# A change to a kernel

A Trainium2 kernel in raw Bass. Each change is traced through the code before it is run; then its result is given, and at the end why.

## The inputs

From the reference program:

~~~python
kernel_name = 'mk_macaron_d1_jaxref_r4_a1d12e'
_drawn_inputs = setup_inputs
def setup_inputs(seed: int=0):
    np.random.seed(seed)
    _w = jnp.asarray
    def _L0_attn_setup():
        import jax, jax.numpy as jnp
        import numpy as np
        D_MODEL = 512
        key = jax.random.key(seed)
        kx, kw, kb = jax.random.split(key, 3)
        B, T, D = (4, 1024, D_MODEL)
        x = jax.random.normal(kx, (B, T, D), dtype=jnp.float32)
        scale = 1.0 / np.sqrt(D)
        W = jax.random.uniform(kw, (D, 3 * D), dtype=jnp.float32, minval=-scale, maxval=scale)
        b = jax.random.uniform(kb, (3 * D,), dtype=jnp.float32, minval=-scale, maxval=scale)
        return {'x': x, 'W': W, 'b': b}
    _L0_attn_in = _L0_attn_setup()
    def _L0_ffn_setup():
        import jax, jax.numpy as jnp
        import numpy as np
        EPS = 1e-06
        Q_B = 128.0
        def layer_norm(x):
            mean = jnp.mean(x, axis=-1, keepdims=True)
            var = jnp.var(x, axis=-1, keepdims=True)
            return (x - mean) / jnp.sqrt(var + EPS)
        def absmax_quant(x):
            gamma = jnp.max(jnp.abs(x), axis=-1, keepdims=True)
            x_hat = jnp.clip(x * Q_B / gamma, -Q_B + EPS, Q_B - EPS)
            return x_hat * gamma / Q_B
        def ternarize_weights(w):
            gamma = jnp.mean(jnp.abs(w))
            return jnp.sign(jnp.round(w / (gamma + EPS))) * gamma
        def bitlinear(x, w):
            xn = layer_norm(x)
            x_hat = xn + jax.lax.stop_gradient(absmax_quant(xn) - xn)
            w_hat = w + jax.lax.stop_gradient(ternarize_weights(w) - w)
            return jnp.einsum('bsd,od->bso', x_hat, w_hat)
        key = jax.random.key(seed)
        k1, k2, k3 = jax.random.split(key, 3)
        B, S, D = (4, 512, 512)
        x = jax.random.normal(k1, (B, S, D), dtype=jnp.float32)
        w_fc = jax.random.normal(k2, (4 * D, D), dtype=jnp.float32) / np.sqrt(D)
        w_proj = jax.random.normal(k3, (D, 4 * D), dtype=jnp.float32) / np.sqrt(4 * D)
        return {'x': x, 'w_fc': w_fc, 'w_proj': w_proj}
    _L0_ffn_in = _L0_ffn_setup()
    _d = {'L0_attn_x': _L0_attn_in['x'], 'L0_attn_W': _L0_attn_in['W'], 'L0_attn_b': _L0_attn_in['b'], 'L0_ffn_w_fc': _L0_ffn_in['w_fc'], 'L0_ffn_w_proj': _L0_ffn_in['w_proj']}
    _x0 = _d['L0_attn_x']
    _d['L0_attn_x'] = jax.random.normal(jax.random.fold_in(jax.random.key(seed), 1), (2, 2048, 512), dtype=_x0.dtype)
    del _x0
    return _d
def setup_inputs(seed=0):
    import zlib
    import numpy as np
    out = dict(_drawn_inputs(seed))
    spreads = {}
    factors = {'L0_attn_b': 8.0}
    for name, (base, spread) in spreads.items():
        noise = np.random.default_rng([zlib.crc32(name.encode()), seed]).standard_normal(out[name].shape)
        drawn = base * np.exp(spread * noise) if base else spread * noise
        out[name] = jnp.asarray(drawn.astype(out[name].dtype))
    for name, factor in factors.items():
        out[name] = (out[name] * factor).astype(out[name].dtype)
    return out
~~~

## The kernel

This version passes the check below. Parts that the changes do not touch are left out, as marked.

~~~python
from contextlib import ExitStack
import concourse.bass as bass
from concourse import mybir
F32 = mybir.dt.float32
F16 = mybir.dt.float16
ALU = mybir.AluOpType
ACT = mybir.ActivationFunctionType
AX = mybir.AxisListType
P = 128
EPS_LN = 1e-5
EPS_BIT = 1e-6
XS = 2048.0
US = 1024.0
GS = 2.0 ** -5
TS = GS * US
def wait(eng, sem, value):
    if isinstance(value, int) and value <= 0:
        return
    eng.wait_ge(sem, value)
def macaron_kernel(nc, x, WT, W, b, wfT, wpT, out):
    NB, T, D = x.shape
    F = wfT.shape[1]
    DC = D // P
    FB = F // P
    SUB = 4
    TOK = SUB * P
    NT = NB * T // TOK
    TPB = T // TOK
    LAG = 4
    STEPS = FB
    NS = NT * SUB
# ... lines 32 to 36 left out
    W_v = W.rearrange("(c p) n -> p c n", p=P)
    b_v = b.rearrange("(c p) -> p c", p=P)
    with ExitStack() as ctx:
        def sb(name, shape, dt=F32):
            return ctx.enter_context(nc.sbuf_tensor(name, shape, dt))
        def sem(name):
            return ctx.enter_context(nc.semaphore(name))
        X = sb("X", [P, NS, D])
# ... lines 45 to 48 left out
        G2 = sb("G2", [P, LAG, 2, TOK], F16)
        U = sb("U", [P, 2, 2, DC, D], F16)
# ... lines 51 to 61 left out
        scratch = sb("scratch", [P, 10240])
        def region(a, n, dt=F32):
            r = scratch[:, a:a + n]
            return r.bitcast(dt) if dt != F32 else r
        hl = region(0, 2048, F16).rearrange("p (h s d) -> p h s d", h=2, s=SUB)
        hlA = region(2048, 2048, F16).rearrange("p (h s d) -> p h s d", h=2, s=SUB)
        hlQ = region(4096, 2048, F16).rearrange("p (h s d) -> p h s d", h=2, s=SUB)
        gf = region(6144, 1024).rearrange("p (r t) -> p r t", r=2)
        sq = region(7168, 1024).rearrange("p (r t) -> p r t", r=2)
        vb = region(8192, 1024).rearrange("p (r t) -> p r t", r=2)
        ub = region(9216, 1024).rearrange("p (r t) -> p r t", r=2)
        sums = region(0, 2048).rearrange("p (r t) -> p r t", r=4)
        more = region(8192, 1024).rearrange("p (r t) -> p r t", r=2)
        Wst = region(2048, 3072).rearrange("p (r j d) -> p r j d", r=2, j=3)
        GH = region(6144, 2048, F16).rearrange("p (h c d) -> p h c d", h=2, c=DC)
        term = [region(a, 512) for a in (5120, 5632, 9216)]
        wf_st = X[:, 4 * SUB:8 * SUB, :].rearrange("p (c s) d -> p c (s d)", c=DC)
        wp_st = [X[:, 2 * SUB:4 * SUB, :], region(2048, 4096).rearrange("p (c d) -> p c d", d=D)]
        WT_st = X[:, 4 * SUB:6 * SUB, :]
# ... lines 81 to 105 left out
        def bank(name):
            return ctx.enter_context(nc.psum_tensor(name, [P, 512], F32))
        H = [bank("H0"), bank("H1")]
        A = [bank(f"A{s}") for s in range(SUB)]
        S = [bank("S0"), bank("S1")]
        QB = S + H
# ... lines 112 to 126 left out
        ln_stat, ln_aggr, ln_pre, ln_pow, ln_r, ln_v, ln_hi, ln_lo = (
            {k: sem(f"{n}{k}") for k in "FAQ"} for n in
            ("ln_stat", "ln_aggr", "ln_pre", "ln_pow", "ln_r", "ln_v", "ln_hi", "ln_lo"))
        ln_mean = {k: sem(f"ln_mean{k}") for k in "FA"}
        t_ready, t_saved = sem("t_ready"), sem("t_saved")
# ... lines 132 to 136 left out
        gram_ready, gram_saved = sem("gram_ready"), sem("gram_saved")
        mu_saved = sem("mu_saved")
        qt_ready, qt_saved, q_ready, q_mul, q_add, q_saved = (
            sem(n) for n in ("qt_ready", "qt_saved", "q_ready", "q_mul", "q_add", "q_saved"))
        g_hi, g_lo, g_zero, gt_ready, gt_saved = (sem(n) for n in ("g_hi", "g_lo", "g_zero", "gt_ready", "gt_saved"))
        gu_ready, gu_saved, qd, red_ready, red_chain, s_pow, s_diag, s_row, s_saved = (
            sem(n) for n in ("gu_ready", "gu_saved", "quad_chain", "red_ready", "red_chain",
                             "s_pow", "s_diag", "s_row", "s_saved"))
        qt, red_saved = sem("quad_term"), sem("red_saved")
        thr_p, sc_chain, sc_one = sem("thr_p"), sem("sc_chain"), sem("sc_one")
        POST = 9
        RC = 15
        block = ctx.enter_context(nc.Block())
        @block.sync
        def _(sp):
            sp.dma_start(X[:, 0:SUB, :], x_v[:, 0:SUB, :]).then_inc(s_x[0], 16)
            for c in range(DC):
                sp.dma_start(wf_st[:, c, :], wf_v[:, c, :]).then_inc(s_wf[c], 16)
            for c in range(4):
                sp.dma_start(wp_st[c // 2][:, 4 * (c % 2):4 * (c % 2) + 4, :],
                             wp_v[:, 4 * c:4 * c + 4, :]).then_inc(s_wp[c], 16)
            with nc.allow_non_contiguous_dma(reason="the bias, one element per partition"):
                sp.dma_start(bcol[:], b_v).then_inc(s_b, 16)
            sp.dma_start(X[:, SUB:2 * SUB, :], x_v[:, SUB:2 * SUB, :]).then_inc(s_x[1], 16)
            sp.wait_ge(tern_f, 4)
            sp.dma_start(WT_st, WT_v[:, 0:8, :]).then_inc(s_WT, 16)
            sp.dma_start(W_st, W_v[:, :, 0:2 * D].rearrange("p c (j d) -> p c j d", j=2)).then_inc(s_W, 16)
            sp.wait_ge(tern_p, 4)
            for t in (2, 3):
                sp.dma_start(X[:, t * SUB:(t + 1) * SUB, :],
                             x_v[:, t * SUB:(t + 1) * SUB, :]).then_inc(s_x[t], 16)
            sp.wait_ge(ub_prod, 8)
            for t in range(4, NT):
                sp.dma_start(X[:, t * SUB:(t + 1) * SUB, :],
                             x_v[:, t * SUB:(t + 1) * SUB, :]).then_inc(s_x[t], 16)
            for o in range(NB):
                sp.wait_ge(gram_ready, DC * TPB * (o + 1))
                if o:
                    sp.wait_ge(qt_ready, SUB * 2)
                for c in range(DC):
                    if c >= 2:
                        sp.wait_ge(qd, 6 * (DC * o + c - 1))
                    sp.dma_start(Wst[:, c % 2], W_v[:, DC - 1 - c, :].rearrange("p (j d) -> p j d", j=3)
                                 ).then_inc(s_wst[c % 2], 16)
            with sp.Fori(0, NT - 1) as m:
                sp.wait_ge(x_sub, SUB * (m + NT + 1))
                sp.dma_start(out_v[:, bass.ts(m, SUB), :], X[:, bass.ts(m, SUB), :]).then_inc(out_stored, 16)
            for s in range(SUB):
                r = (NT - 1) * SUB + s
                sp.wait_ge(x_sub, SUB * (2 * NT - 1) + s + 1)
                sp.dma_start(out_v[:, r, :], X[:, r, :]).then_inc(out_stored, 16)
            sp.wait_ge(out_stored, 16 * (NT - 1 + SUB))
        @block.gpsimd
        def _(pool):
# ... lines 191 to 196 left out
            for m in (id32, id16):
                nc.gpsimd.affine_select(out=m[:], in_=m[:], compare_op=ALU.not_equal, fill=1.0, base=0,
                                        pattern=[[-1, P]], channel_multiplier=1).then_inc(const_ready, 1)
            def rsqrt(dst, src, pre, done, k, per=1):
                pool.wait_ge(pre, per * (k + 1))
                nc.gpsimd.tensor_tensor(dst[:], src[:], half[:], ALU.pow).then_inc(done, 1)
            def tile(n, gram, nxt):
                if gram:
                    rsqrt(pwA, veA, ln_pre["A"], ln_pow["A"], n - 1)
                if nxt:
                    rsqrt(pw, ve, ln_pre["F"], ln_pow["F"], n + 1)
                rsqrt(pwP, veP, post_pre, post_pow, n)
# ... lines 209 to 224 left out
        def _(pe):
# ... lines 226 to 232 left out
            def fc(n, b):
                B = FB * n + b
                wait(pe, gelu_done, B - 1)
                for c in range(DC):
                    for h in range(2):
                        last = nc.tensor.matmul(H[b % 2][:], wf[:, c, b * P:(b + 1) * P], xT[:, h, c, :],
                                                start=(c == 0 and h == 0), stop=(c == DC - 1 and h == 1))
                last.then_inc(h_ready, 1)
            def proj(n, b):
                pe.wait_ge(lo_done, FB * n + b + 1)
                if b == 0:
                    wait(pe, x_sub, SUB * n)
                for s in range(SUB):
                    for h in range(2):
                        last = nc.tensor.matmul(A[s][:], G2[:, b % LAG, h, s * P:(s + 1) * P], wp[:, b, :],
                                                start=(b == 0 and h == 0), stop=(b == FB - 1 and h == 1))
                    if b == FB - 1:
                        last.then_inc(p_sub, 1)
                if b < FB - 1:
                    last.then_inc(proj_done, 1)
            def gram(n, m):
                if m == 0:
                    pe.wait_ge(ln_lo["A"], SUB * n)
                if m < 2 and n_has_q[0]:
                    pe.wait_ge(q_mul, SUB * (n - (NT - 1)) + 3 + m)
                if m >= 2:
                    pe.wait_ge(gram_saved, DC * (n - 1) + m - 1)
                w = D - m * P
                g = S[m % 2]
                for s in range(SUB):
                    for i, (l, r) in enumerate(((0, 0), (0, 1), (1, 0))):
                        last = nc.tensor.matmul(g[:, 0:w], hlA[:, l, s, m * P:(m + 1) * P],
                                                hlA[:, r, s, m * P:D],
                                                start=(s == 0 and i == 0), stop=(s == SUB - 1 and i == 2))
                if m == DC - 1:
                    for c in range(DC):
                        for s in range(SUB):
                            for h in range(2):
                                last = nc.tensor.matmul(g[:, 256 + c:257 + c], hlA[:, h, s, c * P:(c + 1) * P],
                                                        ones16[:, 0:1], start=(s == 0 and h == 0),
                                                        stop=(s == SUB - 1 and h == 1))
                last.then_inc(gram_ready, 1)
            def q_transpose(n, s):
                m = n - (NT - 1)
                if s >= 2:
                    pe.wait_ge(q_mul, SUB * m + s - 1)
                transposes(s, m, hlQ, ln_lo["Q"], S[s % 2], qt_ready)
            def q_product(n, s):
                m = n - (NT - 1)
                pe.wait_ge(qt_saved, SUB * m + s + 1)
                for c in range(DC):
                    for i, (l, r) in enumerate(((0, 0), (0, 1), (1, 0))):
                        last = nc.tensor.matmul(S[s % 2][:], qT[:, s % 2, l, c, :], U[:, 0, r, c, :],
                                                start=(c == 0 and i == 0), stop=(c == DC - 1 and i == 2))
                last.then_inc(q_ready, 1)
            n_has_q = [False]
            def tile(n, with_gram, with_q, nxt, hooks=None):
                n_has_q[0] = with_q
                for b in range(LAG):
                    if b == 0:
                        pe.wait_ge(t_saved, SUB * (n + 1))
                    if hooks:
                        hooks(b)
                    fc(n, b)
                for b in range(LAG, STEPS):
                    if hooks:
                        hooks(b)
                    fc(n, b)
                    if hooks and (b - LAG) % 4 == 0:
                        pe.wait_ge(tern_p, (b - LAG) // 4 + 1)
                    proj(n, b - LAG)
                    if with_q:
                        for s in {4: (0, 1), 7: (2,), 8: (3,)}.get(b, ()):
                            q_transpose(n, s)
                        if b in (5, 6, 8, 9):
                            q_product(n, (5, 6, 8, 9).index(b))
                    if with_gram and 10 <= b < 14:
                        gram(n, b - 10)
                for i in range(SUB):
                    if nxt:
                        if i < 2:
                            if with_gram:
                                pe.wait_ge(gram_saved, DC * (n - 1) + 3 + i)
                            elif with_q:
                                pe.wait_ge(q_mul, SUB * (n - (NT - 1)) + 3 + i)
                            elif hooks:
                                pe.wait_ge(tsum_saved, 1)
                        elif i == 2:
                            pe.wait_ge(t_saved, SUB * (n + 1) + 1)
                        else:
                            pe.wait_ge(post_step, POST * n + 4)
                        transposes(i, n + 1, hl, ln_lo["F"], S[i % 2], t_ready)
                    if i == 2:
                        stats(n, nxt)
                    if hooks and i == 0:
                        pe.wait_ge(tern_p, 4)
                    proj(n, FB - LAG + i)
            def stats(n, nxt):
                pe.wait_ge(acc_done, FB * (n + 1))
                if nxt:
# ... lines 333 to 338 left out
            def quad(o, n):
                pe.wait_ge(g_lo, DC * (o + 1))
                pe.wait_ge(t_saved, SUB * (n + 2))
                for h in range(2):
                    ps = S[h][:].bitcast(F16)
                    k = 0
                    for i in range(DC - 1):
                        for j in range(i + 1, DC):
                            last = nc.tensor.transpose(ps[:, k * P:(k + 1) * P], GH[:, h, i, j * P:(j + 1) * P],
                                                       id16[:])
                            k += 1
                    last.then_inc(gt_ready, 1)
                for g in range(DC):
                    m = DC - 1 - g
                    if g == 1:
                        pe.wait_ge(gt_saved, 2 * (o + 1))
                    for j, r in ((1, 0), (0, 1)):
                        r += 2 if g % 2 == 0 else 0
                        if g >= 2:
                            pe.wait_ge(gu_saved, 2 * (DC * o + g - 2) + r % 2 + 1)
                        for c in reversed(range(DC)) if g else range(DC):
                            first_c = DC - 1 if g else 0
                            last_c = DC - 1 - first_c
                            for i, (l, h) in enumerate(((0, 0), (0, 1), (1, 0))):
                                last = nc.tensor.matmul(QB[r][:], GH[:, l, c, m * P:(m + 1) * P], U[:, j, h, c, :],
                                                        start=(c == first_c and i == 0),
                                                        stop=(c == last_c and i == 2))
                        last.then_inc(gu_ready, 1)
                pe.wait_ge(qd, 6 * DC * (o + 1))
                for r in range(6):
                    a = (sums[:, r, :] if r < 4 else more[:, r - 4, :])
                    for c in range(DC):
                        last = nc.tensor.matmul(S[0][:, DC * r + c:DC * r + c + 1], a[:, c * P:(c + 1) * P],
                                                ones32[:, 0:1], start=True, stop=True)
                last.then_inc(red_ready, 1)
            def rows(o, n):
                pe.wait_ge(t_saved, SUB * (n + 2))
                for j in range(2):
                    pe.wait_ge(s_diag, 2 * o + j + 1)
                    for c in range(DC):
                        last = nc.tensor.matmul(S[j][:, c * P:(c + 1) * P], ones32[:], diag[:, j, c, :],
                                                start=True, stop=True)
                    last.then_inc(s_row, 1)
            pe.wait_ge(const_ready, 7)
            for i in range(SUB):
                if i >= 2:
                    pe.wait_ge(t_saved, i - 1)
# ... lines 386 to 430 left out
        def _(act):
            def ln_wait(kind, k, half, before=None):
                if half:
                    act.wait_ge(ln_lo[kind], SUB * k + 2)
                else:
                    if kind == "F":
                        act.wait_ge(ln_r["F"], 4 * (k + 1))
                    elif kind == "A":
                        act.wait_ge(ln_r["A"], 2 * (k + 1))
                    if before:
                        act.wait_ge(*before)
            def ln_rows(kind, k, t, dst, half):
                for s in (2 * half, 2 * half + 1):
                    if kind == "F":
                        nb, r = nbF[:, s:s + 1], rf[:, s:s + 1]
                    else:
                        nb, r = nbA[:, bass.ds(SUB * t + s, 1)], rA[:, bass.ds(SUB * t + s, 1)]
                    nc.scalar.activation(vb[:, s % 2, :], X[:, SUB * t + s, :], ACT.Identity, bias=nb, scale=r
                                         ).then_inc(ln_v[kind], 1)
                for s in (2 * half, 2 * half + 1):
                    act.wait_ge(ln_v[kind], SUB * k + s + 1)
                    nc.scalar.activation(dst[:, 0, s, :], vb[:, s % 2, :], ACT.Copy).then_inc(ln_hi[kind], 1)
            def save_transposed(i, k, dst, ready, done):
                act.wait_ge(ready, SUB * k + i + 1)
                nc.scalar.activation(dst, S[i % 2][:].bitcast(F16).rearrange("p (h c t) -> p h c t", h=2, c=DC),
                                     ACT.Copy).then_inc(done, 1)
            def gelu(n, b):
                B = FB * n + b
                act.wait_ge(h_ready, B + 1)
                wait(act, acc_done, B - 1)
                nc.scalar.activation(gf[:, b % 2, :], H[b % 2][:], ACT.Gelu, scale=hscale[:, 0:1]
                                     ).then_inc(gelu_done, 1)
            def split(n, b, rows):
                B = FB * n + b
                act.wait_ge(gelu_done, B + 1)
                if b >= LAG:
                    act.wait_ge(proj_done, (FB - 1) * n + b - LAG + 1)
                else:
                    wait(act, p_sub, SUB * n)
                nc.scalar.activation(G2[:, b % LAG, 0, :], gf[:, b % 2, :], ACT.Copy, scale=kap[:, 0:1]
                                     ).then_inc(hi_done, 1)
                wait(act, acc_done, B - 1)
                if rows:
                    kind, k, t, dst, half, before = rows
                    ln_wait(kind, k, half, before)
                nc.scalar.activation(sq[:, b % 2, :], gf[:, b % 2, :], ACT.Square).then_inc(sq_done, 1)
            def tile(n, with_gram, with_q, nxt, hooks=None):
                m = n - (NT - 1)
                t = n + 1 - NT if with_q else n + 1
                a, f = (5, 13) if with_q else (4, 11)
                for b in range(STEPS + 1):
                    if b < STEPS:
                        gelu(n, b)
                    rows = []
                    if with_q and b in (1, 3):
                        rows = ["Q", m, m, hlQ, b // 2, (ln_lo["F"], SUB * (n + 1))]
                    if with_gram and b in (a, a + 2):
                        rows = ["A", n - 1, n - 1, hlA, (b - a) // 2,
                                (ln_lo["Q"], SUB * (m + 1)) if with_q else (ln_lo["F"], SUB * (n + 1))]
                    if nxt and b in (f, f + 2):
                        rows = ["F", n + 1, t, hl, (b - f) // 2,
                                (ln_lo["A"], SUB * n) if with_gram else (ln_lo["Q"], SUB * (m + 1)) if with_q
                                else (ln_lo["F"], SUB)]
                    if b:
                        split(n, b - 1, rows)
                    if rows:
                        ln_rows(*rows[:-1])
                    if hooks:
                        hooks(b)
                    if with_q:
                        for s in {5: (0, 1), 8: (2,), 9: (3,)}.get(b, ()):
                            act.wait_ge(qt_ready, SUB * m + s + 1)
                            if s >= 2:
                                act.wait_ge(q_ready, SUB * m + s - 1)
                            nc.scalar.activation(qT[:, s % 2], S[s % 2][:].bitcast(F16).rearrange(
                                "p (h c t) -> p h c t", h=2, c=DC), ACT.Copy).then_inc(qt_saved, 1)
                if nxt:
                    for i in range(SUB):
                        if i == 0:
                            act.wait_ge(h_ready, FB * (n + 1))
                        save_transposed(i, n + 1, xT[:, :, :, i * P:(i + 1) * P], t_ready, t_saved)
            act.wait_ge(s_x[0], 16)
            for j in range(2):
                ln_wait("F", 0, j)
                ln_rows("F", 0, 0, hl, j)
            for i in range(SUB):
# ... lines 517 to 542 left out
            def quad(o):
                act.wait_ge(gt_ready, 2 * o + 1)
                k = 0
                for i in range(DC - 1):
                    w = DC - 1 - i
                    last = nc.scalar.activation(
                        GH[:, 0, i + 1:DC, i * P:(i + 1) * P],
                        S[0][:].bitcast(F16)[:, k * P:(k + w) * P].rearrange("p (c d) -> p c d", c=w), ACT.Copy)
                    k += w
                last.then_inc(gt_saved, 1)
            quad(0)
            with act.Fori(TPB + 1, NT - 1) as n:
                tile(n, True, False, True)
            with act.Fori(NT - 1, NT + 1) as n:
                tile(n, True, True, True)
            quad(1)
            with act.Fori(NT + 1, NT + 3) as n:
                tile(n, False, True, True)
            with act.Fori(NT + 3, 2 * NT - 1) as n:
                tile(n, False, True, True)
            tile(2 * NT - 1, False, False, False)
        @block.vector
        def _(dve):
            V = nc.vector
            def ln_stats(kind, k, s, row):
                V.bn_stats((st if kind == "F" else stA)[:, s, :], X[:, row, :]).then_inc(ln_stat[kind], 1)
            def ln_var(kind, k, t):
                stats = st if kind == "F" else stA
                A0 = 5 * k
                dve.wait_ge(ln_stat[kind], SUB * (k + 1))
                V.tensor_tensor(msum[:], stats[:, :, 1], stats[:, :, 4], ALU.add).then_inc(ln_aggr[kind], 1)
                V.tensor_tensor(mdif[:], stats[:, :, 1], stats[:, :, 4], ALU.subtract).then_inc(ln_aggr[kind], 1)
                V.tensor_tensor(vsum[:], stats[:, :, 2], stats[:, :, 5], ALU.add).then_inc(ln_aggr[kind], 1)
                dve.wait_ge(ln_aggr[kind], A0 + 2)
                V.scalar_tensor_tensor(vdif[:], mdif[:], D / 4.0, mdif[:], ALU.mult, ALU.mult
                                       ).then_inc(ln_aggr[kind], 1)
                mean = mF[:] if kind == "F" else mA[:]
                V.tensor_scalar(mean, msum[:], 0.5, None, ALU.mult).then_inc(ln_mean[kind], 1)
                dve.wait_ge(ln_aggr[kind], A0 + 4)
                V.tensor_tensor(vtot[:], vsum[:], vdif[:], ALU.add).then_inc(ln_aggr[kind], 1)
                dve.wait_ge(ln_aggr[kind], A0 + 5)
                if kind == "A":
                    V.tensor_scalar(veA[:], vtot[:], 1.0 / D, EPS_LN, ALU.mult, ALU.add).then_inc(ln_pre["A"], 1)
                else:
                    V.tensor_scalar(ve[:], vtot[:], (1.0 + EPS_BIT) / D, EPS_LN * EPS_BIT, ALU.mult, ALU.add
                                    ).then_inc(ln_pre["F"], 1)
                    V.reciprocal(rz[:], vtot[:]).then_inc(ln_r["F"], 1)
            def ln_scale(kind, k, t):
                if kind == "A":
                    dve.wait_ge(ln_pow["A"], k + 1)
                    V.tensor_scalar(rA[:, bass.ts(t, SUB)], pwA[:], XS, None, ALU.mult).then_inc(ln_r["A"], 1)
                    dve.wait_ge(ln_r["A"], 2 * k + 1)
                    dve.wait_ge(ln_mean["A"], k + 1)
                    V.scalar_tensor_tensor(nbA[:, bass.ts(t, SUB)], mA[:], -1.0, rA[:, bass.ts(t, SUB)],
                                           ALU.mult, ALU.mult).then_inc(ln_r["A"], 1)
                else:
                    dve.wait_ge(ln_r["F"], 4 * k + 1)
                    V.tensor_tensor(zz[:], rz[:], vtot[:], ALU.mult).then_inc(ln_r["F"], 1)
                    dve.wait_ge(ln_r["F"], 4 * k + 2)
                    dve.wait_ge(ln_pow["F"], k + 1)
                    V.scalar_tensor_tensor(rf[:], pw[:], XS, zz[:], ALU.mult, ALU.mult).then_inc(ln_r["F"], 1)
                    dve.wait_ge(ln_r["F"], 4 * k + 3)
                    dve.wait_ge(ln_mean["F"], k + 1)
                    V.scalar_tensor_tensor(nbF[:], mF[:], -1.0, rf[:], ALU.mult, ALU.mult).then_inc(ln_r["F"], 1)
            def ln_low(kind, k, s, dst):
                dve.wait_ge(ln_hi[kind], SUB * k + s + 1)
                dve.wait_ge(ln_v[kind], SUB * k + s + 1)
                V.tensor_tensor(dst[:, 1, s, :], vb[:, s % 2, :], dst[:, 0, s, :], ALU.subtract
                                ).then_inc(ln_lo[kind], 1)
            def ln_lows(kind, k, half, dst):
                ln_low(kind, k, 2 * half, dst)
                ln_low(kind, k, 2 * half + 1, dst)
            def hidden(n, b):
                B = FB * n + b
                dve.wait_ge(hi_done, B + 1)
                V.scalar_tensor_tensor(G2[:, b % LAG, 1, :], gf[:, b % 2, :], kap[:, 0:1], G2[:, b % LAG, 0, :],
                                       ALU.mult, ALU.subtract).then_inc(lo_done, 1)
                if b == 0:
                    V.tensor_copy(acc1[:], gf[:, 0, :]).then_inc(acc_one, 1)
                else:
                    dve.wait_ge(acc_one, B)
                    V.tensor_tensor(acc1[:], acc1[:], gf[:, b % 2, :], ALU.add).then_inc(acc_one, 1)
                dve.wait_ge(sq_done, B + 1)
                if b == 0:
                    V.tensor_copy(acc2[:], sq[:, 0, :]).then_inc(acc_done, 1)
                else:
                    dve.wait_ge(acc_done, B)
                    V.tensor_tensor(acc2[:], acc2[:], sq[:, b % 2, :], ALU.add).then_inc(acc_done, 1)
# ... lines 631 to 648 left out
            def post_rows(n, t):
                dve.wait_ge(post_step, POST * n + 7)
                dve.wait_ge(post_pow, n + 1)
                V.scalar_tensor_tensor(cP[:], pwP[:], cs[:, 0:1], zP[:], ALU.mult, ALU.mult
                                       ).then_inc(post_step, 1)
                dve.wait_ge(post_step, POST * n + 8)
                V.tensor_tensor(nmc[:], negmk[:], cP[:], ALU.mult).then_inc(post_step, 1)
                dve.wait_ge(post_step, POST * (n + 1))
                for s in range(SUB):
                    row = SUB * t + s
                    V.scalar_tensor_tensor(X[:, row, :], Tsum[:], nmc[:, s:s + 1], X[:, row, :],
                                           ALU.mult, ALU.add).then_inc(x_pre, 1)
                for s in range(SUB):
                    row = SUB * t + s
                    dve.wait_ge(x_pre, SUB * n + s + 1)
                    dve.wait_ge(p_sub, SUB * n + s + 1)
                    V.scalar_tensor_tensor(X[:, row, :], A[s][:], cP[:, s:s + 1], X[:, row, :],
                                           ALU.mult, ALU.add).then_inc(x_sub, 1)
            def gram_add(n, m):
                dve.wait_ge(gram_ready, DC * (n - 1) + m + 1)
                w = D - m * P
                if m == DC - 1:
                    V.scalar_tensor_tensor(mu[:], S[m % 2][:, 256:256 + DC], TS / XS, mu[:],
                                           ALU.mult, ALU.add).then_inc(mu_saved, 1)
                V.scalar_tensor_tensor(Gacc[:, m, m * P:D], S[m % 2][:, 0:w], GS / XS / XS, Gacc[:, m, m * P:D],
                                       ALU.mult, ALU.add).then_inc(gram_saved, 1)
            def q_add_rows(n, s):
                m = n - (NT - 1)
                row = SUB * m + s
                k = SUB * m + s
                dve.wait_ge(q_ready, k + 1)
                if s >= 2:
                    dve.wait_ge(q_saved, k - 1)
                V.tensor_tensor(ub[:, s % 2, :], S[s % 2][:], Srow[:], ALU.mult).then_inc(q_mul, 1)
                V.tensor_tensor(X[:, row, :], X[:, row, :], Brow[:], ALU.add).then_inc(q_add, 1)
                dve.wait_ge(q_mul, k + 1)
                dve.wait_ge(q_add, k + 1)
                V.tensor_tensor(X[:, row, :], X[:, row, :], ub[:, s % 2, :], ALU.add).then_inc(q_saved, 1)
            def tile(n, with_gram, with_q, nxt, hooks=None):
                m = n - (NT - 1)
                t = n + 1 - NT if with_q else n + 1
                a, f = (5, 13) if with_q else (4, 11)
                if hooks is None:
                    post_rows(n - 1, n - 1 if with_gram else n - 1 - NT)
                for b in range(STEPS):
                    if with_gram and b == 0:
                        dve.wait_ge(x_sub, SUB * n)
                    if with_q and b in (7, 10):
                        dve.wait_ge(q_saved, SUB * m + (2 if b == 7 else 4))
                    hidden(n, b)
                    if hooks:
                        hooks(b)
                    if with_q:
                        if b in (1, 3):
                            ln_lows("Q", m, b // 2, hlQ)
                        if b in (5, 6, 8, 9):
                            q_add_rows(n, (5, 6, 8, 9).index(b))
                    if with_gram:
                        if b < 2:
                            for s in (2 * b, 2 * b + 1):
                                ln_stats("A", n - 1, s, SUB * (n - 1) + s)
                        if b == 1:
                            ln_var("A", n - 1, n - 1)
                        if b == 2:
                            ln_scale("A", n - 1, n - 1)
                        if b in (a, a + 2):
                            ln_lows("A", n - 1, (b - a) // 2, hlA)
                        if 10 <= b < 14:
                            gram_add(n, b - 10)
                    if nxt:
                        if b in ((7, 10) if with_q else (6, 8)):
                            for s in ((0, 1) if b < 8 else (2, 3)):
                                ln_stats("F", n + 1, s, SUB * t + s)
                        if b == (10 if with_q else 8):
                            ln_var("F", n + 1, t)
                        if b == f - 2:
                            ln_scale("F", n + 1, t)
                        if b in (f, f + 2):
                            ln_lows("F", n + 1, (b - f) // 2, hl)
                post_scalars(n)
# ... lines 729 to 853 left out
            def quad(o):
                dve.wait_ge(gram_saved, DC * TPB * (o + 1))
                for m in range(DC):
                    V.tensor_copy(GH[:, 0, m, m * P:D], Gacc[:, m, m * P:D]).then_inc(g_hi, 1)
                for m in range(DC):
                    dve.wait_ge(g_hi, DC * o + m + 1)
                    V.tensor_tensor(GH[:, 1, m, m * P:D], Gacc[:, m, m * P:D], GH[:, 0, m, m * P:D],
                                    ALU.subtract).then_inc(g_lo, 1)
                dve.wait_ge(gt_ready, 2 * (o + 1))
                k = 0
                for i in range(DC - 1):
                    w = DC - 1 - i
                    last = V.tensor_copy(GH[:, 1, i + 1:DC, i * P:(i + 1) * P],
                                         S[1][:].bitcast(F16)[:, k * P:(k + w) * P].rearrange("p (c d) -> p c d", c=w))
                    k += w
                last.then_inc(gt_saved, 1)
                for g in range(DC):
                    m = DC - 1 - g
                    r = 2 if g % 2 == 0 else 0
                    G0 = 6 * (DC * o + g)
                    dve.wait_ge(s_wst[g % 2], 16 * (2 * o + g // 2 + 1))
                    wq_, wk_, wv_ = (Wst[:, g % 2, j, :] for j in range(3))
                    for i, w in enumerate((wk_, wv_, wq_)):
                        dst = (sums[:, 3, :], more[:, 0, :], more[:, 1, :])[i]
                        if g == 0:
                            V.tensor_scalar(dst, w, mu[:, m:m + 1], None, ALU.mult).then_inc(qd, 1)
                        else:
                            V.scalar_tensor_tensor(dst, w, mu[:, m:m + 1], dst, ALU.mult, ALU.add
                                                   ).then_inc(qd, 1)
                    dve.wait_ge(gu_ready, 2 * (DC * o + g) + 1)
                    if g == 0:
                        V.tensor_tensor(sums[:, 0, :], QB[r][:], wk_, ALU.mult).then_inc(qd, 1)
                        V.tensor_tensor(sums[:, 1, :], QB[r][:], wv_, ALU.mult).then_inc(gu_saved, 1)
                        dve.wait_ge(gu_ready, 2 * (DC * o + g) + 2)
                        V.tensor_tensor(sums[:, 2, :], QB[r + 1][:], wq_, ALU.mult).then_inc(gu_saved, 1)
                        dve.wait_ge(gu_saved, 2 * DC * o + 2)
                        V.memset(pad[:, 0:1], 0.0).then_inc(qd, 1)
                        V.memset(pad[:, 1:2], 0.0).then_inc(qd, 1)
                    else:
                        dve.wait_ge(qd, G0)
                        V.tensor_tensor(term[0], QB[r][:], wk_, ALU.mult).then_inc(qt, 1)
                        V.tensor_tensor(term[1], QB[r][:], wv_, ALU.mult).then_inc(gu_saved, 1)
                        dve.wait_ge(qt, (DC - 1) * o + g)
                        V.tensor_tensor(sums[:, 0, :], sums[:, 0, :], term[0], ALU.add).then_inc(qd, 1)
                        dve.wait_ge(gu_ready, 2 * (DC * o + g) + 2)
                        V.tensor_tensor(term[2], QB[r + 1][:], wq_, ALU.mult).then_inc(gu_saved, 1)
                        dve.wait_ge(gu_saved, 2 * (DC * o + g) + 1)
                        V.tensor_tensor(sums[:, 1, :], sums[:, 1, :], term[1], ALU.add).then_inc(qd, 1)
                        dve.wait_ge(gu_saved, 2 * (DC * o + g) + 2)
                        V.tensor_tensor(sums[:, 2, :], sums[:, 2, :], term[2], ALU.add).then_inc(qd, 1)
                dve.wait_ge(qd, 6 * DC * (o + 1))
                V.memset(Gacc[:], 0.0).then_inc(g_zero, 1)
                V.memset(mu[:], 0.0).then_inc(g_zero, 1)
                dve.wait_ge(g_zero, 2 * (o + 2))
                dve.wait_ge(red_ready, o + 1)
                V.tensor_copy(red[:], S[0][:, 0:24]).then_inc(red_saved, 1)
            def quad_scale(o):
# ... lines 911 to 944 left out
                chain_v(V.tensor_tensor(sc2[:], kv[:], ip[:], ALU.mult))
                V.tensor_scalar(scol[:], sc2[:], 1.0 / (XS * US), None, ALU.mult).then_inc(sc_one, 1)
                V.tensor_tensor(bsc[:], sc2[:], n_q, ALU.mult).then_inc(sc_one, 1)
                dve.wait_ge(sc_one, 2 * (o + 1))
# ... lines 949 to 952 left out
            def quad_rows(o):
                for j, row in ((0, Srow), (1, Brow)):
                    dve.wait_ge(s_row, 2 * o + j + 1)
                    V.tensor_copy(row[:], S[j][:]).then_inc(s_saved, 1)
                dve.wait_ge(s_saved, 2 * (o + 1))
            quad(0)
            quad_scale(0)
            with dve.Fori(TPB + 1, NT - 1) as n:
                tile(n, True, False, True)
            quad_rows(0)
            with dve.Fori(NT - 1, NT + 1) as n:
                tile(n, True, True, True)
            quad(1)
            quad_scale(1)
            with dve.Fori(NT + 1, NT + 3) as n:
                tile(n, False, True, True)
            quad_rows(1)
            with dve.Fori(NT + 3, 2 * NT - 1) as n:
                tile(n, False, True, True)
            tile(2 * NT - 1, False, False, False)
            post_rows(2 * NT - 1, NT - 1)
def kernel(L0_attn_x, L0_attn_W, L0_attn_b, L0_ffn_w_fc, L0_ffn_w_proj):
    import numpy as np
    import concourse.bacc as bacc
    from concourse.bass_utils import run_bass_kernel_spmd as run
    nc = bacc.Bacc("TRN2", target_bir_lowering=False, num_devices=1)
    arrays = {
        "x": np.ascontiguousarray(L0_attn_x),
        "WT": np.ascontiguousarray(np.transpose(L0_attn_W)),
        "W": np.ascontiguousarray(L0_attn_W),
        "b": np.ascontiguousarray(L0_attn_b),
        "wfT": np.ascontiguousarray(np.transpose(L0_ffn_w_fc)),
        "wpT": np.ascontiguousarray(np.transpose(L0_ffn_w_proj)),
    }
    args = [nc.dram_tensor(n, a.shape, F32, kind="ExternalInput").ap() for n, a in arrays.items()]
    out = nc.dram_tensor("out", arrays["x"].shape, F32, kind="ExternalOutput").ap()
    macaron_kernel(nc, *args, out)
    return run(nc, [arrays], core_ids=[0]).results[0]["out"]
~~~

## The check

Each version is built for the chip and then run in the instruction-level simulator with its race detector on. The run must end, and the outputs must be finite and agree with the reference within bounds. A version can fail by a data race, a semaphore race, a deadlock, NaN or inf, wrong values, a read of memory that it has not written, or a refusal by the build. The simulator fills memory that was never written with NaN and refuses most reads of bytes that still belong to an earlier tile.

## Change 1, to the kernel above

~~~diff
--- before.py
+++ after.py
@@ -70,11 +70,11 @@
         sq = region(7168, 1024).rearrange("p (r t) -> p r t", r=2)
         vb = region(8192, 1024).rearrange("p (r t) -> p r t", r=2)
         ub = region(9216, 1024).rearrange("p (r t) -> p r t", r=2)
-        sums = region(0, 2048).rearrange("p (r t) -> p r t", r=4)
+        sums = G2[:].rearrange("p a h t -> p (a h t)").bitcast(F32).rearrange("p (r t) -> p r t", r=4)
         more = region(8192, 1024).rearrange("p (r t) -> p r t", r=2)
-        Wst = region(2048, 3072).rearrange("p (r j d) -> p r j d", r=2, j=3)
+        Wst = [region(a, 1536).rearrange("p (j d) -> p j d", j=3) for a in (2048, 0)]
         GH = region(6144, 2048, F16).rearrange("p (h c d) -> p h c d", h=2, c=DC)
-        term = [region(a, 512) for a in (5120, 5632, 9216)]
+        term = [region(a, 512) for a in (3584, 1536, 9216)]
         wf_st = X[:, 4 * SUB:8 * SUB, :].rearrange("p (c s) d -> p c (s d)", c=DC)
         wp_st = [X[:, 2 * SUB:4 * SUB, :], region(2048, 4096).rearrange("p (c d) -> p c d", d=D)]
         WT_st = X[:, 4 * SUB:6 * SUB, :]
@@ -170,13 +170,14 @@
                 sp.dma_start(X[:, t * SUB:(t + 1) * SUB, :],
                              x_v[:, t * SUB:(t + 1) * SUB, :]).then_inc(s_x[t], 16)
             for o in range(NB):
-                sp.wait_ge(gram_ready, DC * TPB * (o + 1))
-                if o:
-                    sp.wait_ge(qt_ready, SUB * 2)
                 for c in range(DC):
+                    if c == 0:
+                        sp.wait_ge(gram_ready, DC * TPB * (o + 1))
+                    if c == 1:
+                        sp.wait_ge(t_ready, SUB * (TPB * (o + 1) + 2))
                     if c >= 2:
                         sp.wait_ge(qd, 6 * (DC * o + c - 1))
-                    sp.dma_start(Wst[:, c % 2], W_v[:, DC - 1 - c, :].rearrange("p (j d) -> p j d", j=3)
+                    sp.dma_start(Wst[c % 2], W_v[:, DC - 1 - c, :].rearrange("p (j d) -> p j d", j=3)
                                  ).then_inc(s_wst[c % 2], 16)
             with sp.Fori(0, NT - 1) as m:
                 sp.wait_ge(x_sub, SUB * (m + NT + 1))
@@ -294,6 +295,11 @@
                     if hooks:
                         hooks(b)
                     fc(n, b)
+                    if with_q and b == 0:
+                        q_transpose(n, 0)
+                        q_transpose(n, 1)
+                    if with_q and b >= 2:
+                        q_product(n, b - 2)
                 for b in range(LAG, STEPS):
                     if hooks:
                         hooks(b)
@@ -302,10 +308,10 @@
                         pe.wait_ge(tern_p, (b - LAG) // 4 + 1)
                     proj(n, b - LAG)
                     if with_q:
-                        for s in {4: (0, 1), 7: (2,), 8: (3,)}.get(b, ()):
-                            q_transpose(n, s)
-                        if b in (5, 6, 8, 9):
-                            q_product(n, (5, 6, 8, 9).index(b))
+                        if b in (5, 6):
+                            q_transpose(n, b - 3)
+                        if b in (7, 8):
+                            q_product(n, b - 5)
                     if with_gram and 10 <= b < 14:
                         gram(n, b - 10)
                 for i in range(SUB):
@@ -440,16 +446,17 @@
                     if before:
                         act.wait_ge(*before)
             def ln_rows(kind, k, t, dst, half):
+                buf = ub if kind == "Q" else vb
                 for s in (2 * half, 2 * half + 1):
                     if kind == "F":
                         nb, r = nbF[:, s:s + 1], rf[:, s:s + 1]
                     else:
                         nb, r = nbA[:, bass.ds(SUB * t + s, 1)], rA[:, bass.ds(SUB * t + s, 1)]
-                    nc.scalar.activation(vb[:, s % 2, :], X[:, SUB * t + s, :], ACT.Identity, bias=nb, scale=r
+                    nc.scalar.activation(buf[:, s % 2, :], X[:, SUB * t + s, :], ACT.Identity, bias=nb, scale=r
                                          ).then_inc(ln_v[kind], 1)
                 for s in (2 * half, 2 * half + 1):
                     act.wait_ge(ln_v[kind], SUB * k + s + 1)
-                    nc.scalar.activation(dst[:, 0, s, :], vb[:, s % 2, :], ACT.Copy).then_inc(ln_hi[kind], 1)
+                    nc.scalar.activation(dst[:, 0, s, :], buf[:, s % 2, :], ACT.Copy).then_inc(ln_hi[kind], 1)
             def save_transposed(i, k, dst, ready, done):
                 act.wait_ge(ready, SUB * k + i + 1)
                 nc.scalar.activation(dst, S[i % 2][:].bitcast(F16).rearrange("p (h c t) -> p h c t", h=2, c=DC),
@@ -474,23 +481,21 @@
                     kind, k, t, dst, half, before = rows
                     ln_wait(kind, k, half, before)
                 nc.scalar.activation(sq[:, b % 2, :], gf[:, b % 2, :], ACT.Square).then_inc(sq_done, 1)
-            def tile(n, with_gram, with_q, nxt, hooks=None):
+            def tile(n, with_gram, with_q, nxt, hooks=None, next_q=True):
                 m = n - (NT - 1)
                 t = n + 1 - NT if with_q else n + 1
-                a, f = (5, 13) if with_q else (4, 11)
+                f = 12 if with_q else 11
                 for b in range(STEPS + 1):
                     if b < STEPS:
                         gelu(n, b)
                     rows = []
-                    if with_q and b in (1, 3):
-                        rows = ["Q", m, m, hlQ, b // 2, (ln_lo["F"], SUB * (n + 1))]
-                    if with_gram and b in (a, a + 2):
-                        rows = ["A", n - 1, n - 1, hlA, (b - a) // 2,
-                                (ln_lo["Q"], SUB * (m + 1)) if with_q else (ln_lo["F"], SUB * (n + 1))]
+                    if with_q and next_q and b in (11, 13):
+                        rows = ["Q", m + 1, m + 1, hlQ, (b - 11) // 2, (q_saved, SUB * (m + 1))]
+                    if with_gram and b in (4, 6):
+                        rows = ["A", n - 1, n - 1, hlA, (b - 4) // 2, (ln_lo["F"], SUB * (n + 1))]
                     if nxt and b in (f, f + 2):
                         rows = ["F", n + 1, t, hl, (b - f) // 2,
-                                (ln_lo["A"], SUB * n) if with_gram else (ln_lo["Q"], SUB * (m + 1)) if with_q
-                                else (ln_lo["F"], SUB)]
+                                (ln_lo["A"], SUB * n) if with_gram else (ln_lo["F"], SUB * (n + 1))]
                     if b:
                         split(n, b - 1, rows)
                     if rows:
@@ -498,7 +503,7 @@
                     if hooks:
                         hooks(b)
                     if with_q:
-                        for s in {5: (0, 1), 8: (2,), 9: (3,)}.get(b, ()):
+                        for s in {1: (0, 1), 6: (2,), 7: (3,)}.get(b, ()):
                             act.wait_ge(qt_ready, SUB * m + s + 1)
                             if s >= 2:
                                 act.wait_ge(q_ready, SUB * m + s - 1)
@@ -553,13 +558,17 @@
             quad(0)
             with act.Fori(TPB + 1, NT - 1) as n:
                 tile(n, True, False, True)
+            for j in range(2):
+                ln_wait("Q", 0, j)
+                ln_rows("Q", 0, 0, hlQ, j)
             with act.Fori(NT - 1, NT + 1) as n:
                 tile(n, True, True, True)
             quad(1)
             with act.Fori(NT + 1, NT + 3) as n:
                 tile(n, False, True, True)
-            with act.Fori(NT + 3, 2 * NT - 1) as n:
+            with act.Fori(NT + 3, 2 * NT - 2) as n:
                 tile(n, False, True, True)
+            tile(2 * NT - 2, False, True, True, next_q=False)
             tile(2 * NT - 1, False, False, False)
         @block.vector
         def _(dve):
@@ -605,9 +614,10 @@
                     dve.wait_ge(ln_mean["F"], k + 1)
                     V.scalar_tensor_tensor(nbF[:], mF[:], -1.0, rf[:], ALU.mult, ALU.mult).then_inc(ln_r["F"], 1)
             def ln_low(kind, k, s, dst):
+                buf = ub if kind == "Q" else vb
                 dve.wait_ge(ln_hi[kind], SUB * k + s + 1)
                 dve.wait_ge(ln_v[kind], SUB * k + s + 1)
-                V.tensor_tensor(dst[:, 1, s, :], vb[:, s % 2, :], dst[:, 0, s, :], ALU.subtract
+                V.tensor_tensor(dst[:, 1, s, :], buf[:, s % 2, :], dst[:, 0, s, :], ALU.subtract
                                 ).then_inc(ln_lo[kind], 1)
             def ln_lows(kind, k, half, dst):
                 ln_low(kind, k, 2 * half, dst)
@@ -684,25 +694,25 @@
                 dve.wait_ge(q_mul, k + 1)
                 dve.wait_ge(q_add, k + 1)
                 V.tensor_tensor(X[:, row, :], X[:, row, :], ub[:, s % 2, :], ALU.add).then_inc(q_saved, 1)
-            def tile(n, with_gram, with_q, nxt, hooks=None):
+            def tile(n, with_gram, with_q, nxt, hooks=None, next_q=True):
                 m = n - (NT - 1)
                 t = n + 1 - NT if with_q else n + 1
-                a, f = (5, 13) if with_q else (4, 11)
+                f = 12 if with_q else 11
                 if hooks is None:
                     post_rows(n - 1, n - 1 if with_gram else n - 1 - NT)
                 for b in range(STEPS):
                     if with_gram and b == 0:
                         dve.wait_ge(x_sub, SUB * n)
-                    if with_q and b in (7, 10):
-                        dve.wait_ge(q_saved, SUB * m + (2 if b == 7 else 4))
+                    if with_q and b in (5, 9):
+                        dve.wait_ge(q_saved, SUB * m + (2 if b == 5 else 4))
                     hidden(n, b)
                     if hooks:
                         hooks(b)
                     if with_q:
-                        if b in (1, 3):
-                            ln_lows("Q", m, b // 2, hlQ)
-                        if b in (5, 6, 8, 9):
-                            q_add_rows(n, (5, 6, 8, 9).index(b))
+                        if next_q and b in (11, 13):
+                            ln_lows("Q", m + 1, (b - 11) // 2, hlQ)
+                        if b in (2, 3, 7, 8):
+                            q_add_rows(n, (2, 3, 7, 8).index(b))
                     if with_gram:
                         if b < 2:
                             for s in (2 * b, 2 * b + 1):
@@ -711,15 +721,16 @@
                             ln_var("A", n - 1, n - 1)
                         if b == 2:
                             ln_scale("A", n - 1, n - 1)
-                        if b in (a, a + 2):
-                            ln_lows("A", n - 1, (b - a) // 2, hlA)
+                        if b in (4, 6):
+                            ln_lows("A", n - 1, (b - 4) // 2, hlA)
                         if 10 <= b < 14:
                             gram_add(n, b - 10)
                     if nxt:
-                        if b in ((7, 10) if with_q else (6, 8)):
-                            for s in ((0, 1) if b < 8 else (2, 3)):
+                        s01, s23 = (5, 9) if with_q else (7, 8)
+                        if b in (s01, s23):
+                            for s in ((0, 1) if b == s01 else (2, 3)):
                                 ln_stats("F", n + 1, s, SUB * t + s)
-                        if b == (10 if with_q else 8):
+                        if b == s23:
                             ln_var("F", n + 1, t)
                         if b == f - 2:
                             ln_scale("F", n + 1, t)
@@ -872,7 +883,7 @@
                     r = 2 if g % 2 == 0 else 0
                     G0 = 6 * (DC * o + g)
                     dve.wait_ge(s_wst[g % 2], 16 * (2 * o + g // 2 + 1))
-                    wq_, wk_, wv_ = (Wst[:, g % 2, j, :] for j in range(3))
+                    wq_, wk_, wv_ = (Wst[g % 2][:, j, :] for j in range(3))
                     for i, w in enumerate((wk_, wv_, wq_)):
                         dst = (sums[:, 3, :], more[:, 0, :], more[:, 1, :])[i]
                         if g == 0:
@@ -959,6 +970,8 @@
             quad_scale(0)
             with dve.Fori(TPB + 1, NT - 1) as n:
                 tile(n, True, False, True)
+            ln_lows("Q", 0, 0, hlQ)
+            ln_lows("Q", 0, 1, hlQ)
             quad_rows(0)
             with dve.Fori(NT - 1, NT + 1) as n:
                 tile(n, True, True, True)
@@ -967,8 +980,9 @@
             with dve.Fori(NT + 1, NT + 3) as n:
                 tile(n, False, True, True)
             quad_rows(1)
-            with dve.Fori(NT + 3, 2 * NT - 1) as n:
+            with dve.Fori(NT + 3, 2 * NT - 2) as n:
                 tile(n, False, True, True)
+            tile(2 * NT - 2, False, True, True, next_q=False)
             tile(2 * NT - 1, False, False, False)
             post_rows(2 * NT - 1, NT - 1)
 def kernel(L0_attn_x, L0_attn_W, L0_attn_b, L0_ffn_w_fc, L0_ffn_w_proj):
~~~

### Trace

**Step 1, the hunks in order.**
- Views: `sums` moves from scratch 0..2047 to all of `G2`. `Wst` becomes two regions, 2048..3583 and 0..1535. `term` moves to 3584, 1536 and 9216.
- SP: the `Wst` loads wait on `gram_ready` (c=0) and `t_ready` (c=1); the `qt_ready` wait goes.
- PE tile: q_transpose 0 and 1 go from b=4 to b=0, products 0 and 1 to b=2 and 3, transposes 2 and 3 to b=5 and 6, products 2 and 3 to b=7 and 8. Banks S0 and S1.
- ACT: the Q rows use `ub` in place of `vb` and are made one tile ahead (b=11, 13). The A and F steps and the qT saves shift, and a Q prologue stands before tile 7.
- DVE: lows, stats and q_add_rows shift to match. The Fori is split for `next_q=False`, and `Wst[g % 2]` is indexed as a list.

Constants: NT=8, TPB=4, DC=4, FB=16, SUB=4.

**Step 2, `sums` on `G2`.** `G2` holds 4·2·512 = 4096 fp16, that is 2048 fp32, so the 4×512 shape fits. Can DVE overwrite G2 while proj still reads it? DVE first does `dve.wait_ge(gt_ready, 2 * (o + 1))`, and those transposes follow proj in PE order. The Trainium skill (TensorE) says matmuls complete in program order, so this holds. The next writer is ACT's split in the following tile, behind `h_ready` of an fc that follows the reduction matmuls on PE. Those matmuls waited for `qd`. Ordered on both sides.

**Step 3, `Wst` and `term`.** Wst[0] and term[0] lie in hlA. `gram_ready` 16 and 32 mean that grams 0..3 and 0..7 have been read. Wst[1] and term[1] lie in hl (0..2047). The `t_ready` wait is 24 for o=0 and 40 for o=1. Tile n's tail brings the count to 4(n+2), so tile 4 gives 24 and tile 8 gives 40. That closes the load of c=1. Loads c=2 and 3 wait for 6 `qd` per group, and each group does make 6 increments. term[1] is written after `gt_ready`, hence after PE's `t_saved` wait. hlQ (4096..6143) is no longer overlapped, so the removed `qt_ready` wait is not missed.

**Step 4, Q rows in `ub`.** At tile 7, b=11, ACT waits `(q_saved, SUB * (m + 1))` = 4, so all ub reads of m=0 are done. hlQ was last read by transpose 3 at b=6, and ACT waited for its `qt_ready` at b=7. The prologue writes ub after quad(0)'s term[2]; tile 5's `h_ready` comes after PE's `qd` wait. rA for m+1=1 was written in tile 2, and for m+1=7 in tile 8, before tile 13 makes those rows. Each m from 0 to 7 gets four `ln_lo["Q"]`: the prologue and then tiles 7..13. The counts agree.

**Step 5, does the new schedule stop?** At b=2 DVE waits `q_ready` 1, from PE b=2. That product needs `qt_saved` 1, from ACT b=1, which needs PE b=0. PE b=5 needs `q_mul` 1, from DVE b=2. ACT b=6 needs `qt_ready` 3 and `q_ready` 1, both available. PE b=7 needs `qt_saved` 3. DVE's b=9 wait on `q_saved` 4 comes after its adds at b=7 and 8. In the prologue, ACT's second half waits `ln_lo["Q"]` 2, which DVE gives after post_scalars(6); the transposed saves ACT owes PE come earlier on ACT. No cycle appears. The body of post_scalars is left out.

**Step 6, F and A rows in `vb`.** In a gram tile, A at b=4 waits ln_lo F of 4(n+1), and F waits ln_lo A of 4n. Without gram, F at b=12 waits the previous F lows. The Q rows at 11 and 13 use another buffer. F stats at 5 and 9 follow `q_saved` 2 and 4. The shift to 7 and 8 in plain tiles keeps ln_var after all four rows. Fine.

**Step 7, bank S0 and S1 at the early transposes.** What did the old position order? At b=4, `proj(n, 0)` preceded the transposes with `pe.wait_ge(lo_done, FB * n + b + 1)`, which needs DVE's hidden(n,0), and so everything DVE issues before it. At b=0 that is gone. What remains is `t_saved`, fc's `gelu_done`, and the `ln_lo["Q"]` wait inside transposes (body left out).

Ordinary boundary: S holds the transposes saved by ACT, and `pe.wait_ge(t_saved, SUB * (n + 1))` covers them; stats' bank was freed by the `post_step` wait. Closed.

Boundary after quad(1), into tile 9: PE's last quad work writes `S[0][:, DC * r + c:...]` and raises `red_ready`. DVE then does `V.tensor_copy(red[:], S[0][:, 0:24]).then_inc(red_saved, 1)`. On PE, tile 9 needs `t_saved` 40, already met since quad itself waited for it, and fc(9,0) needs `gelu_done` 143, an ACT count of tile 8. Then q_transpose(9,0) writes S[0]: s=0 has no `q_mul` wait, and `ln_lo["Q"]` for m=2 was raised in tile 8, before DVE entered quad(1). No printed wait puts DVE's copy before this write.

**Step 8, the same at rows.** `rows` fills S[0] and S[1] and raises `s_row`. DVE's `quad_rows` copies them, `V.tensor_copy(row[:], S[j][:]).then_inc(s_saved, 1)`, and only DVE is shown waiting on `s_saved`. Before tile 7, `ln_lows("Q", 0, ...)` is issued ahead of quad_rows(0), so ln_lo Q reaching 4 says nothing of the copies. Then fc(7,0) (`gelu_done` 111) and transposes 0 and 1 write S[0] and S[1] with the Srow and Brow copies unordered. Before tile 11, ln_lo Q for m=4 comes from tile 10, also earlier than quad_rows(1).

The fc's eight matmuls probably give DVE time, so values may survive, but that is timing and not an order. The Trainium skill (PSUM) states that a TensorE write against a VectorE read in one bank and quadrant is a collision that the hardware does not arbitrate.

PE's main sequence (lines 386 to 430) is left out. A wait there on `s_saved` and `red_saved` would close both cases. The old schedule did not need one, since lo_done supplied the order, and the diff adds none.

**Step 9, weighing.** The buffer moves and counts close. The open place is PE's early q_transpose into S0 and S1 against DVE's copies of the rows (tile 7, met first; tile 11) and of `red` (tile 9). On the printed lines nothing orders them, so the race detector should report a PSUM conflict. The doubt lies in the unseen PE main lines. The forecast is a data race.

Verdict before the run: it fails with a data race (chance of passing: 35 in 100).

### Result

The version failed with a data race.

~~~text
PsumBankConflict: PSUM bank conflict (core 0): DVE READ(S0) and the earlier PE WRITE(S0) both use PSUM bank 6, partitions 0-31, and nothing orders them: the earlier instruction is PE instruction #2766 and engine DVE is only synchronized with PE instructions through #2746.
Prior Instruction I-1836 :  PE Matmult out=[dt.float16@S0_set+896:[[1024, 128], [1, 128]]] in=[dt.float16@id16_set:[[128, 128], [1, 128]], dt.float16@scratch_set+10624:[[20480, 128], [1, 128]]] start_tensor_calc=True stop_tensor_calc=True is_transpose=True tile_size=(128, 128) tile_position=(0, 0)  update:S[qt_ready]++1
Current Instruction I-7476 : DVE TensorCopy wait:S[s_row]>=1 out=[dt.float32@Srow_set:[[512, 128], [1, 512]]] in=[dt.float32@S0_set:[[512, 128], [1, 512]]]  update:S[s_saved]++1
~~~

## Trying a fix

Step 8 found it: DVE's quad_rows(0) copy of S0, waiting s_row 1, against PE's #2766, the last q_transpose(7, 0) write with qt_ready. PE must wait for s_saved after rows and, for step 7's same slip, for red_saved after quad.

~~~diff
--- before.py
+++ after.py
@@ -378,4 +378,5 @@
                                                 ones32[:, 0:1], start=True, stop=True)
                 last.then_inc(red_ready, 1)
+                pe.wait_ge(red_saved, o + 1)
             def rows(o, n):
                 pe.wait_ge(t_saved, SUB * (n + 2))
@@ -386,4 +387,5 @@
                                                 start=True, stop=True)
                     last.then_inc(s_row, 1)
+                pe.wait_ge(s_saved, 2 * (o + 1))
             pe.wait_ge(const_ready, 7)
             for i in range(SUB):
~~~

Both waits stand before any later PE write to S0 or S1. DVE adds two s_saved per quad_rows and one red_saved per quad, so the counts are 2, 4 and 1, 2. The copies need nothing that PE issues after these waits, so no cycle is expected. The risk is an unseen call site of rows or quad, or a second conflict that this first one hid; a pass is more likely. Chance of passing: 82 in 100.

The patched version passed the check.

The run confirms the two waits together; neither was tested alone, and the patched version was not run on a chip. The patch cures the fault: PE cannot write S0 or S1 before DVE's copies are complete. It gives up overlap, since `fc(7, 0)` now waits as well, though a wait before `q_transpose(n, 0)` would do. After `quad(0)` the `red_saved` wait is likely spare: `proj`'s `lo_done` precedes the first printed S0 write.

## Why change 1 failed

The deciding rule is the message's: two engines on one PSUM bank and the same partitions, here 0-31, need an order between them. The passing kernel had at least two. `proj(n, 0)` waited for `lo_done`, raised by DVE after `quad_rows(0)`, and the Q lows for m=0 ran inside tile 7, after the copies. A chip is exposed too: by the Trainium skill (PSUM) such a pair is not arbitrated, and a transpose landing before the copy leaves wrong data in `Srow`.

The trace in hindsight. Step 8 decided it. Its caveat "The fc's eight matmuls probably give DVE time" is false as far as the message shows: the PE write is named as the earlier access, and DVE must finish four Q lows, which need ACT's new prologue, before it copies.

Step 7's second fault, `red` at tile 9, likely stood in the failing version too, but no run showed it. The patched version closes it with the `red_saved` wait, and step 8's tile 11 case with the `s_saved` wait.

Steps 7 and 8 rested on unseen PE main lines and the unseen body of transposes; the result settles the doubt for tile 7's pair. The counts 111, 143, 24 and 40 hold.

To carry over. When PE work on a shared PSUM bank moves ahead of a wait, list every access by another engine that the old wait or the old place of its producer ordered implicitly, including one-off copies between loops, and find the wait or chain of waits that still orders each.
